# A change to a kernel

A Trainium2 kernel in raw Bass. Each change is traced through the code before it is run; then its result is given, and at the end why.

## The inputs

From the reference program:

~~~python
kernel_name = 'mk_gnn_preln_d4_gnn_r32_db1a64'
~~~

The reference program's inputs, by name, type and shape:

~~~text
x: float32 [3125, 256]
src: int32 [53125]
dst: int32 [53125]
edge_attr_3: float32 [53125, 3]
edge_type_3: int32 [53125]
edge_weight: float32 [53125]
node_type_4: int32 [3125]
L0_gnn_W: float32 [256, 256]
L0_gnn_b: float32 [256]
L0_gnn_W1: float32 [256, 256]
L0_gnn_b1: float32 [256]
L0_gnn_W2: float32 [256, 256]
L0_gnn_b2: float32 [256]
L1_gnn_W: float32 [256, 256]
L1_gnn_b: float32 [256]
L2_gnn_W_Q: float32 [3, 4, 8, 32, 32]
L2_gnn_W_K: float32 [3, 4, 8, 32, 32]
L2_gnn_W_V: float32 [3, 4, 8, 32, 32]
L2_gnn_W_E: float32 [3, 3, 8, 32, 32]
L2_gnn_mu: float32 [3, 8, 3]
L2_gnn_Wo: float32 [3, 256, 256]
L2_gnn_bo: float32 [3, 256]
L2_gnn_ln1_g: float32 [3, 256]
L2_gnn_ln1_b: float32 [3, 256]
L2_gnn_ln2_g: float32 [3, 256]
L2_gnn_ln2_b: float32 [3, 256]
L2_gnn_w1: float32 [3, 256, 1024]
L2_gnn_b1: float32 [3, 1024]
L2_gnn_w2: float32 [3, 1024, 256]
L2_gnn_b2: float32 [3, 256]
L2_gnn_out_g: float32 [256]
L2_gnn_out_b: float32 [256]
L3_gnn_W: float32 [256, 256]
L3_gnn_a_src: float32 [8, 32]
L3_gnn_a_dst: float32 [8, 32]
L3_gnn_edge_W: float32 [256, 3]
L3_gnn_edge_b: float32 [256]
L3_gnn_bias: float32 [256]
~~~

## The kernel

This version passes the check below. Parts that the changes do not touch are left out, as marked.

~~~python
import concourse.bass as bass
from concourse import mybir
from contextlib import ExitStack
F32 = mybir.dt.float32
I32 = mybir.dt.int32
U8 = mybir.dt.uint8
ALU = mybir.AluOpType
ACT = mybir.ActivationFunctionType
AX = mybir.AxisListType
P = 128
N = 3125
NB = 25
NP = NB * P
D = 256
H = 8
HD = D // H
# ... lines 17 to 25 left out
KT = 4
# ... lines 27 to 29 left out
U = 5
WT = 16
WP, WQ, WG = WT // 2, WT // 4, NT // WT
# ... lines 33 to 36 left out
SRC, DST = 0, 1
assert NPR % (2 * GP) == 0 and NB % U == 0 and T % 22 == 0 and NT % WT == 0 and NT % 4 == 0 and CH <= P
def wait(eng, sem, value):
    if isinstance(value, int) and value <= 0:
        return
    eng.wait_ge(sem, value)
    if not isinstance(value, int):
        eng.nop(nofuse=True)
def at(tensor, index):
    if isinstance(index, int):
        return tensor[:, index, :]
    return tensor[:, bass.ds(index, 1), :].rearrange("p a b -> p (a b)")
def spread(ap, axis, count):
    shape = list(ap.shape)
    shape.insert(axis, count)
    return ap.unsqueeze(axis).broadcast_to(shape)
def load_blocks(nc, engine, c, first, count):
    _, blocks = nc.values_load_multi_w_load_instructions(
        c.block_i[0:1, bass.ds(first + GP, count)], engines=[engine], min_val=0, max_val=NB - 1,
        skip_runtime_bounds_check_because="the table of blocks holds none above NB - 1")
    return blocks
class Stage:
# ... lines 59 to 70 left out
    def sb(self, name, shape, dt=F32):
        return self.stack.enter_context(self.nc.sbuf_tensor(f"{self.name}_{name}", shape, dt))
    def ps(self, name, shape, dt=F32):
        return self.stack.enter_context(self.nc.psum_tensor(f"{self.name}_{name}", shape, dt))
    def sem(self, name):
        self.sems.append(self.stack.enter_context(self.nc.semaphore(f"{self.name}_{name}")))
        return self.sems[-1]
# ... lines 78 to 81 left out
        filled, counted, made = st.sem("filled"), st.sem("counted"), st.sem("made")
        count_i, turns_i = st.sb("count_i", [P, P], I32), st.sb("turns_i", [P, NPR], I32)
        part_i, eighth_i = st.sb("part_i", [P, 1], I32), st.sb("eighth_i", [P, 1], I32)
        part, eighth, within = (st.sb(x, [P, 1]) for x in ("part", "eighth", "within"))
        split = st.sem("split")
        block = st.block()
        @block.gpsimd
        def _(pool):
            pool.memset(c.ident[:, :], 0.0).then_inc(filled, 1)
            pool.memset(c.ones[:, :], 1.0).then_inc(filled, 1)
            pool.memset(c.blank[:, :], 0.0)
            pool.iota(count_i[:, :], pattern=[[1, P]], base=0, channel_multiplier=0)
            pool.iota(turns_i[:, :], pattern=[[1, NPR]], base=0, channel_multiplier=0)
            pool.iota(part_i[:, :], pattern=[[1, 1]], base=0, channel_multiplier=1).then_inc(counted, 1)
            pool.wait_ge(filled, 2)
            pool.affine_select(out=c.ident[:, :], in_=c.ident[:, :], compare_op=ALU.not_equal, fill=1.0, base=0,
                               pattern=[[-1, P]], channel_multiplier=1)
# ... lines 99 to 120 left out
        cleared, landed, packed, counted, summed, stored = (
            st.sem(x) for x in ("cleared", "landed", "packed", "counted", "summed", "stored"))
        block = st.block()
        whole = E // T
        cut = whole // 16 * 16
# ... lines 126 to 163 left out
        def _(pe):
            pe.wait_ge(counted, NB + 1)
            pe.matmul(total[:, :], c.ones[:, :], less[:, :], start=True, stop=True).then_inc(summed, 1)
def pair_tables(st, c):
    size, size_i, nothing = st.sb("size", [P, NB]), st.sb("size_i", [P, NB], I32), st.sb("nil", [P, NB])
    offset, step = st.sb("offset", [P, NB + 1]), st.sb("step", [P, NB + 1])
    reached, stepped = st.sb("reached", [P, NPR, NB + 1]), st.sb("stepped", [P, NPR, NB + 1])
    start = st.sb("start", [P, NPR])
    done, tables_ready = st.sem("done"), st.sem("tables_ready")
    def steps(dve):
        count = [0]
        def then(instruction):
            count[0] += 1
            instruction.then_inc(done, 1)
            dve.wait_ge(done, count[0])
# ... lines 179 to 203 left out
        _, starts = nc.values_load_multi_w_load_instructions(
            c.start_i[0:1, i:i + K], engines=[mybir.EngineType.SP], min_val=0, max_val=E,
            skip_runtime_bounds_check_because="the table of starts holds none above E")
# ... lines 207 to 217 left out
        sums, turned = st.ps("sums", [NB, P]), st.ps("turned", [P, NB])
        total = st.sb("total", [NB, P])
        split, marked, hot, used, tallied, flipped = (
            st.sem(x) for x in ("split", "marked", "hot", "used", "tallied", "flipped"))
        landed, blanked = st.sem("landed"), st.sem("blanked")
        tabulate, tables_ready = pair_tables(st, c)
        block = st.block()
        @block.sync
        def _(sp):
            for k in range(KT):
                sp.dma_start(c.sum_rows[k].rearrange("(p t) f -> p (t f)", p=P), c.blank[:, :]).then_inc(blanked, 16)
            sp.wait_ge(tables_ready, 1)
            fetch_pairs(nc, sp, c, landed)
            sp.wait_ge(landed, 16 * NPR)
            sp.wait_ge(blanked, 16 * KT)
# ... lines 233 to 259 left out
        def _(pe):
            for g in range(T // C):
                wait(pe, hot, g + 1)
                for k in range(C):
                    t = g * C + k
                    last = pe.matmul(sums[:, :], highs[g % 2][:, k, :], lows[g % 2][:, k, :], start=t == 0,
                                     stop=t == T - 1)
                last.then_inc(used, 1)
            pe.wait_ge(tallied, 1)
            pe.transpose(turned[:, :], total[:, :], c.ident[0:NB, 0:NB]).then_inc(flipped, 1)
# ... lines 270 to 272 left out
        safe, rooted = st.sem("safe"), st.sem("rooted")
        full, seen = st.sb("full", [P, NB]), st.sb("seen", [P, NB])
        block = st.block()
        @block.vector
        def _(dve):
            dve.tensor_scalar(full[:, :], degree, 1.0, None, ALU.add).then_inc(safe, 1)
            dve.wait_ge(safe, 1)
            dve.memset(degree, 0.0)
            dve.tensor_scalar(seen[:, :], full[:, :], 0.0, None, ALU.is_gt)
            dve.tensor_scalar(full[:, :], full[:, :], 1e-30, None, ALU.max).then_inc(safe, 1)
            dve.wait_ge(safe, 2)
            dve.reciprocal(full[:, :], full[:, :]).then_inc(safe, 1)
            dve.wait_ge(rooted, 1)
            dve.tensor_tensor(c.dinv[:, o, :], c.dinv[:, o, :], seen[:, :], ALU.mult)
        @block.scalar
        def _(act):
            act.wait_ge(safe, 3)
            act.activation(c.dinv[:, o, :], full[:, :], ACT.Sqrt).then_inc(rooted, 1)
def load_pairs(nc, c):
    with Stage(nc, "meta") as st:
        done = st.sem("done")
# ... lines 294 to 305 left out
        flipped, keyed, placed, split, clipped_ready, filled, stored = (
            st.sem(x) for x in ("flipped", "keyed", "placed", "split", "clipped_ready", "filled", "stored"))
        block = st.block()
# ... lines 309 to 324 left out
            def then(instruction):
                count[0] += 1
                instruction.then_inc(done, 1)
                dve.wait_ge(done, count[0])
# ... lines 329 to 386 left out
        def _(act):
            for f in range(4):
                last = act.activation(fields[:, f, :, :], c.raw[:, :, :, 4 + f], ACT.Copy)
            last.then_inc(split, 1)
def normalize(nc, c, name, source, target, relu=False, gain=None, bias=None, add_to=None):
    with Stage(nc, name) as st:
        stats = st.sb("stats", [P, NB, 6])
        mean, var, gap = st.sb("mean", [P, NB]), st.sb("var", [P, NB]), st.sb("gap", [P, NB])
        scaled = [st.sb(f"scaled{s}", [P, D]) for s in range(U)]
        done, safe, rooted, counted = st.sem("done"), st.sem("safe"), st.sem("rooted"), st.sem("counted")
        centered, gained, biased, ended = (st.sem(x) for x in ("centered", "gained", "biased", "ended"))
        block = st.block()
# ... lines 399 to 401 left out
            def then(instruction):
                count[0] += 1
                instruction.then_inc(done, 1)
                dve.wait_ge(done, count[0])
# ... lines 406 to 447 left out
        def _(act):
            act.wait_ge(safe, 1)
            act.activation(gap[:, :], var[:, :], ACT.Sqrt).then_inc(rooted, 1)
# ... lines 451 to 468 left out
def linear(nc, c, name, source, weights, columns, finish, after=None):
    with Stage(nc, name) as st:
        here, here_ready = [st.sb(f"here{s}", [P, D]) for s in range(2)], st.sem("here_ready")
        turned = [st.sb(f"turned{s}", [P, 2, P]) for s in range(2)]
        flips = [st.ps(f"flips{s}", [P, 2, P]) for s in range(2)]
        product = [st.ps(f"product{s}", [P, columns]) for s in range(2)]
        flipped, turned_ready, product_ready, product_free = (
            st.sem(x) for x in ("flipped", "turned_ready", "product_ready", "product_free"))
        stored = st.sem("stored")
        block = st.block()
# ... lines 479 to 481 left out
            def flip(t, s):
                wait(pe, here_ready, t + 1)
                for k in range(2):
                    last = pe.transpose(flips[s][:, k, :], here[s][:, k * P:(k + 1) * P], c.ident[:, :])
                last.then_inc(flipped, 1)
# ... lines 487 to 515 left out
        def _(dve):
            def end(t, s):
                wait(dve, product_ready, t + 1)
                finish(dve, t, s, product[s]).then_inc(product_free, 1)
            each_block(dve, end)
        if after is not None:
            @block.sync
            def _(sp):
                sp.wait_ge(product_free, NB + 2)
                after(sp, stored)
def two_layers(nc, c, name, source, w1, b1, chunks, func, w2, finish):
    with Stage(nc, name) as st:
        here, here_ready = [st.sb(f"here{s}", [P, D]) for s in range(2)], st.sem("here_ready")
        turned = [st.sb(f"turned{s}", [P, 2, P]) for s in range(2)]
        hidden = [st.sb(f"hidden{s}", [P, chunks, P]) for s in range(2)]
        flips = st.ps("flips", [P, 2, P])
        before = [st.ps(f"before{s}", [P, chunks, P]) for s in range(2)]
        product = [st.ps(f"product{s}", [P, D]) for s in range(2)]
        flipped, turned_ready, before_ready, hidden_ready, product_ready, product_free = (
            st.sem(x) for x in ("flipped", "turned_ready", "before_ready", "hidden_ready", "product_ready",
                                "product_free"))
        block = st.block()
# ... lines 538 to 540 left out
            def flip(t, s):
                wait(pe, here_ready, t + 1)
                wait(pe, turned_ready, t + 1)
                for k in range(2):
                    last = pe.transpose(flips[:, k, :], here[s][:, k * P:(k + 1) * P], c.ident[:, :])
                last.then_inc(flipped, 1)
# ... lines 547 to 553 left out
            def down(t, s):
                wait(pe, hidden_ready, t + 1)
                wait(pe, product_free, t + 1)
                for j in range(chunks):
                    last = pe.matmul(product[s][:, :], hidden[s][:, j, :], w2[:, j, :], start=j == 0,
                                     stop=j == chunks - 1)
                last.then_inc(product_ready, 1)
# ... lines 561 to 573 left out
        def _(act):
# ... lines 575 to 577 left out
            def through(t, s):
                wait(act, before_ready, t + 1)
                for j in range(chunks):
                    last = act.activation(hidden[s][:, j, :], before[s][:, j, :], func, bias=b1[:, j:j + 1])
                last.then_inc(hidden_ready, 1)
# ... lines 583 to 590 left out
        def _(dve):
            def end(t, s):
                wait(dve, product_ready, t + 1)
                finish(dve, t, s, product[s]).then_inc(product_free, 1)
            each_block(dve, end)
def spread_sum(nc, c, name):
    ring, hots = 4, 3
    with Stage(nc, name) as st:
# ... lines 599 to 610 left out
        cleared, lowered, identical, spare, hot_ready, same_ready, repeated, moved, row_ready, counted = (
            st.sem(x) for x in ("cleared", "lowered", "identical", "spare", "hot_ready", "same_ready", "repeated",
                                "moved", "row_ready", "counted"))
        mixed_ready, taken, turned, packed, message_ready, delivered = (
# ... lines 615 to 618 left out
        block = st.block()
# ... lines 620 to 638 left out
        def _(sp):
            def load_wide(g):
                if g < WG:
                    wait(sp, repeated, (g - 1) * WQ)
                    wait(sp, same_ready, (g - 1) * WQ)
                    own = c.source_rows[g * WT:(g + 1) * WT, :].rearrange("(a t) e -> a (t e)", a=1)
# ... lines 645 to 648 left out
            for n in range(quads):
                own = slice(n * 4 * P, (n + 1) * 4 * P)
# ... lines 651 to 656 left out
            for s in range(2):
                for stored in (hot_stored, turn_stored):
                    sp.wait_ge(stored[s], 16 * (quads // 2))
        @block.vector
        def _(dve):
            def mark(n):
                wait(dve, mixed_ready, n - hots + 1)
                wait(dve, packed, n - hots + 1)
                dve.tensor_tensor(hot[n % hots][:, :, :], spread(c.count[:, :], 1, 4),
                                  spread(c.local[:, 4 * n:4 * n + 4], 2, P), ALU.is_equal).then_inc(hot_ready, 1)
# ... lines 667 to 679 left out
            def move(n):
                own = slice(4 * n, 4 * n + 4)
# ... lines 682 to 684 left out
            def place(n):
                own = slice(4 * n, 4 * n + 4)
                dve.wait_ge(moved, n + 1)
                dve.tensor_tensor(row_of[:, own], repeats[:, own], c.source[:, own], ALU.add).then_inc(row_ready, 1)
            def tally(j, b):
                dve.wait_ge(turned, j + 1)
                wait(dve, counted, j)
                to = c.degree[:, bass.ds(b, 1)]
                dve.tensor_tensor(to, to, number[:, j:j + 1], ALU.add).then_inc(counted, 1)
# ... lines 694 to 712 left out
        def _(act):
            def deliver(n):
                for i in range(2):
# ... lines 716 to 718 left out
                    act.activation(rows[n % ring][:, 2 * i:2 * i + 2, :], message[n % 2][:, 2 * i:2 * i + 2, :], ACT.Copy
                                   ).then_inc(delivered, 1)
            for n in range(quads):
                act.wait_ge(mixed_ready, n + 1)
                wait(act, message_ready, 2 * (n - 1))
                act.activation(share[n % 2][:, :, :], mixed[n % 2][:, :, 0, :], ACT.Copy).then_inc(taken, 1)
                if n >= 2:
                    act.wait_ge(turn_stored[n % 2], 16 * (n // 2))
                for i in range(2):
                    j = 2 * n + i
                    act.activation(turn8[n % 2][:, 2 * i * P:2 * (i + 1) * P].rearrange("p (u e) -> p u e", u=2),
                                   mixed[n % 2][:, 2 * i:2 * i + 2, 1, :], ACT.Copy, accum_out=number[:, j:j + 1]
                                   ).then_inc(turned, 1)
# ... lines 732 to 736 left out
                act.activation(hot8[n % 2][:, :], hot[n % hots][:, :, :].rearrange("p u n -> p (u n)"), ACT.Copy
# ... lines 738 to 740 left out
        def _(pe):
            def mix(n):
# ... lines 743 to 745 left out
                wait(pe, turned, 2 * (n - 1))
# ... lines 747 to 750 left out
            def send(n, b):
                pe.wait_ge(taken, n + 1)
                for i in range(2):
                    wait(pe, delivered, 2 * (n - 2) + i + 1)
                    for k in range(2):
                        u = 2 * i + k
                        last = pe.matmul(message[n % 2][:, u, :], share[n % 2][:, u, :], at(c.q, b[i])[:, 0:D],
                                         start=True, stop=True)
                    last.then_inc(message_ready, 1)
            pe.wait_ge(identical, 1)
            mix(0)
            for n in range(quads):
                if n % 4 == 0:
                    blocks = load_blocks(nc, mybir.EngineType.PE, c, 2 * n, 8)
# ... lines 765 to 786 stand in the diff
            def then(instruction):
# ... lines 788 to 803 stand in the diff
        rows = [st.sb(f"rows{s}", [P, 4, D]) for s in range(ring)]
        hot = [st.sb(f"hot{s}", [P, 4, P]) for s in range(hots_held)]
        sums = [st.ps(f"sums{s}", [P, 512]) for s in range(held)]
        fields = [st.sb(f"fields{s}", [4, WT, P]) for s in range(2)]
        code = [st.sb(f"code{s}", [P, 4, D]) for s in range(2)]
        code_ps = [st.ps(f"code_ps{s}", [P, 2, D]) for s in range(2)]
        landed = [st.sem(f"landed{s}") for s in range(ring)]
        hot_ready, sums_ready, added, cleared, coded, code_ready = (
            st.sem(x) for x in ("hot_ready", "sums_ready", "added", "cleared", "coded", "code_ready"))
        code_stored, fields_landed = ([st.sem(f"{x}{s}") for s in range(2)] for x in ("code_stored", "fields"))
        block = st.block()
        @block.gpsimd
        def _(pool):
            for n in range(NT // 4):
                wait(pool, sums_ready, 2 * (n - ring + 1))
                for u in range(4):
                    t = 4 * n + u
                    pool.indirect_dma_start(rows[n % ring][:, u, :], None, table,
                                            bass.IndirectOffsetOnAxis(ap=c.index[:, t:t + 1], axis=0)
# ... lines 823 to 826 left out
        def _(dve):
            def mark(n):
                wait(dve, sums_ready, 2 * (n - hots_held + 1))
                dve.tensor_tensor(hot[n % hots_held][:, :, :], spread(c.count[:, :], 1, 4),
                                  spread(c.local[:, 4 * n:4 * n + 4], 2, P), ALU.is_equal).then_inc(hot_ready, 1)
            def add(j, b):
# ... lines 833 to 837 left out
                to = at(target, b)[:, 0:D]
                dve.tensor_tensor(to, to, sums[j % held][:, 0:D], ALU.add).then_inc(added, 1)
            def shift(j):
# ... lines 841 to 843 left out
                dve.scalar_tensor_tensor(code[j // 2 % 2][:, j % 2 * 2:j % 2 * 2 + 2, :], code_ps[j % 2][:, :, :],
                                         0.0, spread(offset, 1, 2), ALU.max, ALU.add).then_inc(code_ready, 1)
# ... lines 846 to 900 left out
def fetch(nc, name, copies):
    with Stage(nc, name) as st:
        landed = st.sem("landed")
        block = st.block()
        @block.sync
        def _(sp):
            for to, source in copies:
                sp.dma_start(to, source).then_inc(landed, 16)
            sp.wait_ge(landed, 16 * len(copies))
def attend(nc, c, name, table, width, values, typed, spare=()):
    index_of = c.typed_index if typed else c.index[:, :]
    held, codes = 3, 4
    with Stage(nc, name) as st:
# ... lines 914 to 919 left out
        turned = [st.sb(f"turned{k}", [P, 4, P]) for k in range(2)]
# ... lines 921 to 928 left out
        gap, fall, diag = st.sb("gap", [H, 1]), st.sb("fall", [H, 1]), st.sb("diag", [H, H])
# ... lines 930 to 937 left out
        if not typed:
            code = [st.sb(f"code{k}", [P, 4, D]) for k in range(codes)]
            code_landed = [st.sem(f"code_landed{k}") for k in range(codes)]
            summed, joined = st.sem("summed"), st.sem("joined")
        landed = [st.sem(f"landed{s}") for s in range(ring)]
# ... lines 943 to 952 left out
        block = st.block()
# ... lines 954 to 967 left out
        def _(sp):
# ... lines 969 to 976 left out
            def load_pens(n):
                wait(sp, zz_ready, n - 1)
                wait(sp, shrink_ready, n - 2)
                own = c.mask_rows[n * WT:(n + 1) * WT, 0:4 * P]
# ... lines 981 to 998 left out
        def _(dve):
            def product(n, q):
# ... lines 1001 to 1106 left out
            for n in range(WG + 1):
                m = n - 1
                more, chain, tail = n < WG, m >= 0, m >= 1
                if chain:
                    blocks = load_blocks(nc, mybir.EngineType.DVE, c, max(m - 1, 0) * WP, 2 * WP if tail else WP)
                    before, now = blocks[0:WP], blocks[-WP:]
# ... lines 1113 to 1178 left out
        def _(act):
# ... lines 1180 to 1193 left out
            def drop(m):
                if m >= 1:
                    wait(act, gap_ready, m)
                    act.activation(fall[:, :], gap[:, :], ACT.Exp, scale=c.linked[:, m:m + 1]).then_inc(fall_ready, 1)
# ... lines 1198 to 1218 left out
        def _(pe):
            def ask(n, q, b):
                quad = n * WQ + q
                wait(pe, turned_ready, quad + 1)
# ... lines 1223 to 1251 left out
            def unflatten(m):
# ... lines 1253 to 1257 left out
                pe.transpose(below_ps, zz[:, :], c.ident[:, :]).then_inc(below_ready, 1)
# ... lines 1259 to 1289 left out
                total(m, 4)
                total(m, 5)
            for j in range(6, WP):
                total(WG - 1, j)
class Buffers:
    pass
def matrix(w):
    return w.rearrange("(k p) n -> p k n", p=P)
def row(v, n):
# ... lines 1299 to 1309 stand in the diff
            return dve.tensor_scalar(at(c.q, t)[:, 0:D], product[:, :], c.dinv[:, SRC, bass.ds(t, 1)] if not
# ... lines 1311 to 1328 stand in the diff
        block = st.block()
        @block.vector
        def _(dve):
            count = [0]
            def then(instruction):
                count[0] += 1
                instruction.then_inc(done, 1)
                dve.wait_ge(done, count[0])
            then(dve.tensor_tensor(c.h[:, :, :], c.acc[:, :, 0:D], c.q[:, :, 0:D], ALU.add))
            then(dve.tensor_tensor(c.h[:, :, :], c.h[:, :, :], spread(c.dinv[:, DST, :], 2, D), ALU.mult))
            then(dve.tensor_tensor(c.h[:, :, :], c.h[:, :, :], spread(bias[:, :], 1, NB), ALU.add))
            then(dve.tensor_scalar(c.h[:, :, :], c.h[:, :, :], 0.0, None, ALU.max))
# ... lines 1341 to 1357 stand in the diff
    types, kinds = a["L2_gnn_W_Q"].shape[1], a["L2_gnn_W_E"].shape[1]
    table = c.kv_rows.rearrange("(y n) w -> n y w", y=kinds)
    parts = 2 + kinds
    with Stage(nc, f"qkv{layer}") as st:
        weights = st.sb("weights", [P, H, parts, HD])
        with Stage(nc, f"fold{layer}") as sf:
            wk, wk_t = sf.sb("wk", [P, H, HD]), sf.sb("wk_t", [HD, H, P])
            we, scale = sf.sb("we", [HD, H, kinds, HD]), sf.sb("scale", [HD, H, kinds])
            flips, folded = sf.ps("flips", [HD, H, P]), sf.ps("folded", [P, 2, 512])
            landed, scaled, flipped, turned, folded_ready = (
                sf.sem(x) for x in ("landed", "scaled", "flipped", "turned", "folded_ready"))
# ... lines 1369 to 1371 left out
            def _(sp):
                for t in range(types):
                    r = slice(t * HD, (t + 1) * HD)
                    for to, name in ((weights[r, :, 0, :], "W_Q"), (weights[r, :, 1, :], "W_V"), (wk[r, :, :], "W_K")):
                        sp.dma_start(to, a[f"L2_gnn_{name}"][layer, t, :, :, :].rearrange("h d e -> d h e")
# ... lines 1377 to 1380 left out
                sp.dma_start(scale[:, :, :].rearrange("p h y -> p (h y)"),
# ... lines 1382 to 1385 left out
            def _(pe):
                pe.wait_ge(landed, 16 * copies)
                for h in range(H):
                    last = pe.transpose(flips[:, h, :], wk[:, h, :], c.ident[:, :])
                last.then_inc(flipped, 1)
                pe.wait_ge(turned, 1)
# ... lines 1392 to 1397 left out
            def _(dve):
                dve.wait_ge(landed, 16 * copies)
                dve.tensor_scalar(scale[:, :, :], scale[:, :, :], float(HD) ** -0.5, None, ALU.mult).then_inc(scaled, 1)
                dve.wait_ge(scaled, 1)
                dve.tensor_tensor(we[:, :, :, :], we[:, :, :, :], spread(scale[:, :, :], 3, HD), ALU.mult
                                  ).then_inc(scaled, 1)
                dve.wait_ge(flipped, 1)
                for k in range(2):
                    last = dve.tensor_copy(wk_t[:, 4 * k:4 * k + 4, :], flips[:, 4 * k:4 * k + 4, :])
                last.then_inc(turned, 1)
# ... lines 1408 to 1412 left out
        turned = [st.sb(f"turned{s}", [P, H, P]) for s in range(2)]
        key_rows = [st.sb(f"key_rows{s}", [P, kinds, D]) for s in range(2)]
        value_rows = [st.sb(f"value_rows{s}", [P, D]) for s in range(2)]
        flips = st.ps("flips", [P, H, P])
        product = [st.ps(f"product{s}", [P, 3, 512]) for s in range(2)]
        here_ready, flipped, turned_ready, product_ready, rows_ready, values_ready, kept = (
            st.sem(x) for x in ("here_ready", "flipped", "turned_ready", "product_ready", "rows_ready",
                                "values_ready", "kept"))
        stored = [st.sem(f"stored{s}") for s in range(2)]
        puts = 1 + kinds
        block = st.block()
# ... lines 1424 to 1442 left out
        def _(dve):
            def part(t, s):
                wait(dve, flipped, t - 1)
# ... lines 1446 to 1450 left out
            def end(t, s, i):
                wait(dve, product_ready, t + 1)
                wait(dve, stored[s], i * (16 * puts))
                for to, source in (pieces(s, 0, at(c.q, t)[:, 0:D].rearrange("p (h e) -> p h e", h=H)) +
                                   pieces(s, 1, value_rows[s][:, :].rearrange("p (h e) -> p h e", h=H))):
                    last = dve.tensor_copy(to, source)
                last.then_inc(values_ready, 1)
# ... lines 1458 to 1463 left out
        def _(act):
# ... lines 1465 to 1470 left out
            def end(t, s, i):
                wait(act, values_ready, t + 1)
                wait(act, stored[s], i * (16 * puts))
                for y in range(kinds):
                    for to, source in pieces(s, 2 + y, key_rows[s][:, y, :].rearrange("p (h e) -> p h e", h=H)):
                        last = act.activation(to, source, ACT.Copy)
                last.then_inc(rows_ready, 1)
            lagged(act, turn, end)
        @block.tensor
        def _(pe):
            def flip(t, s):
                wait(pe, here_ready, t + 1)
                wait(pe, turned_ready, t)
                for h in range(H):
                    last = pe.transpose(flips[:, h, :], here[s][:, h, :, :].rearrange("p y d -> p (y d)"),
                                        c.ident[:, :])
                last.then_inc(flipped, 1)
# ... lines 1488 to 1511 left out
def divide(nc, c, name, floor, finish):
    with Stage(nc, name) as st:
        total = st.sb("total", [P, NB * H])
        done = st.sem("done")
        block = st.block()
# ... lines 1517 to 1519 left out
            def then(instruction):
                count[0] += 1
                instruction.then_inc(done, 1)
                dve.wait_ge(done, count[0])
# ... lines 1524 to 1529 left out
def dense(nc, c, a, l, mask, follow):
    CN = NB // U
    kinds, types = a["L2_gnn_W_E"].shape[1], a["L2_gnn_W_Q"].shape[1]
    parts = 2 + kinds
    OUT, MLP, KEYS = range(3)
    steps = [(OUT, t) for t in range(2 * U)]
# ... lines 1536 to 1544 left out
    drawn = {}
    for i, (kind, t) in enumerate(steps):
# ... lines 1547 to 1552 left out
    with Stage(nc, f"L2d{l}") as st:
        wo, w1, w2 = st.sb("wo", [P, 2, D]), st.sb("w1", [P, 2, 4 * D]), st.sb("w2", [P, 8, D])
        b1, rows = st.sb("b1", [P, 8]), st.sb("rows", [P, 6, D])
        total = st.sb("total", [P, NB * H])
        turned = [st.sb(f"turned{s}", [P, 4, P]) for s in range(3)]
        hidden = [st.sb(f"hidden{s}", [P, 8, P]) for s in range(2)]
        stats = st.sb("stats", [P, 2 * U, 6])
        mean, var, gap = (st.sb(x, [P, 2 * U]) for x in ("mean", "var", "gap"))
        scaled, part = st.sb("scaled", [P, U, D]), st.sb("part", [P, 2, D])
        flips = [st.ps(f"flips{s}", [P, 4, P]) for s in range(2)]
        before = [st.ps(f"before{s}", [P, 4, P]) for s in range(2)]
        product = [st.ps(f"product{s}", [P, 512]) for s in range(2)]
        draft = [st.ps(f"draft{s}", [P, 512]) for s in range(2)]
        done, divided, moved, flipped, turned_ready, product_ready, product_free, before_ready, hidden_ready = (
            st.sem(x) for x in ("done", "divided", "moved", "flipped", "turned_ready", "product_ready",
                                "product_free", "before_ready", "hidden_ready"))
        mid, safe, rooted, centered, gained, first_ready, second_ready = (
            st.sem(x) for x in ("mid", "safe", "rooted", "centered", "gained", "first_ready", "second_ready"))
# ... lines 1571 to 1588 left out
        block = st.block()
        chunk_of_nodes = c.kept_rows.rearrange("(b p) d -> p b d", p=P)
        def own(g):
            return slice(g * U, (g + 1) * U)
# ... lines 1593 to 1636 left out
            def then(instruction):
                count[0] += 1
                instruction.then_inc(done, 1)
                dve.wait_ge(done, count[0])
# ... lines 1641 to 1807 left out
            def root(g):
                lo, hi = (0 if g + 1 < CN else U), (2 * U if g >= 1 else U)
                act.wait_ge(safe, g + 2)
                act.activation(gap[:, lo:hi], var[:, lo:hi], ACT.Sqrt).then_inc(rooted, 1)
# ... lines 1812 to 1876 left out
            def down(t):
                p = drawn[(MLP, t)]
                pe.wait_ge(hidden_ready, 2 * t + 2)
                wait(pe, product_free, p - 1)
                for j in range(8):
                    last = pe.matmul(product[p % 2][:, 0:D], hidden[t % 2][:, j, :], w2[:, j, :], start=j == 0,
                                     stop=j == 7)
                last.then_inc(product_ready, 1)
# ... lines 1885 to 1911 left out
        kind_i, kind = st.sb("kind_i", [P, NB], I32), st.sb("kind", [P, NB])
        cleared, landed, made = st.sem("cleared"), st.sem("landed"), st.sem("made")
        block = st.block()
        full = N // P * P
        @block.sync
        def _(sp):
            sp.wait_ge(cleared, 1)
            sp.dma_start(kind_i[:, 0:NB - 1], a["node_type_4"]).then_inc(landed, 16)
            sp.dma_start(kind_i[0:N - full, NB - 1:NB], a["node_type_4_rest"]).then_inc(landed, 16)
        @block.vector
        def _(dve):
            dve.memset(kind_i[:, :], 0).then_inc(cleared, 1)
            dve.wait_ge(landed, 32)
            dve.tensor_copy(kind[:, :], kind_i[:, :]).then_inc(made, 1)
            dve.wait_ge(made, 1)
            for y in range(mask.shape[1]):
                dve.tensor_scalar(mask[:, y, :], kind[:, :], float(y), None, ALU.is_equal)
# ... lines 1929 to 1931 left out
        block = st.block()
        @block.sync
        def _(sp):
            chip, dram = c.x[:, :, :], c.parked.rearrange("(b p) d -> p b d", p=P)
            sp.dma_start(*((chip, dram) if back else (dram, chip))).then_inc(moved, 16)
            sp.wait_ge(moved, 16)
# ... lines 1938 to 1958 left out
        part, mid = st.sb("part", [P, 2, D]), st.sem("mid")
# ... lines 1960 to 1963 left out
        def end(dve, t, s, product):
            dve.tensor_copy(at(c.h, t), product[:, :])
            dve.tensor_tensor(part[:, s, :], product[:, :], ends[:, :], ALU.mult).then_inc(mid, 1)
            wait(dve, mid, t + 1)
            return dve.tensor_reduce(at(top, t), part[:, s, :].rearrange("p (h d) -> p h d", h=H), AX.X, ALU.add)
# ... lines 1969 to 1977 left out
        bias = st.sb("bias", [P, D])
# ... lines 1979 to 1984 left out
def program(nc, a, out):
    c = Buffers()
    with ExitStack() as ctx:
        def sb(name, shape, dt=F32):
            return ctx.enter_context(nc.sbuf_tensor(name, shape, dt))
        c.ident, c.count = sb("ident", [P, P]), sb("count", [P, P])
        c.x = sb("x", [P, NB, D])
        c.dinv = sb("dinv", [P, 2, NB])
        c.degree, c.spare_row = sb("degree", [P, NB]), sb("spare_row", [P, 1])
# ... lines 1994 to 2000 left out
        c.source_rows = nc.dram_tensor("source_rows", [NT, P], F32, kind="Internal").ap()
        c.sum_rows = [nc.dram_tensor(f"sum_rows{k}", [NP + P, D], F32, kind="Internal").ap() for k in range(KT)]
        c.kv_rows = nc.dram_tensor("kv_rows", [3 * NP, 2 * D], F32, kind="Internal").ap()
        c.feature_rows = nc.dram_tensor("feature_rows", [NP, D + H], F32, kind="Internal").ap()
        c.parked = nc.dram_tensor("parked", [NP, D], F32, kind="Internal").ap()
        c.rows256 = nc.dram_tensor("rows256", [NP, D], F32, kind="Internal").ap()
        c.kept_rows = nc.dram_tensor("kept_rows", [NP, D], F32, kind="Internal").ap()
        c.mask_rows = nc.dram_tensor("mask_rows", [NT, 5 * P], F32, kind="Internal").ap()
# ... lines 2009 to 2012 left out
        with ExitStack() as prep:
            def psb(name, shape, dt=F32):
                return prep.enter_context(nc.sbuf_tensor(name, shape, dt))
            c.ones, c.blank = psb("ones", [P, P]), psb("blank", [P, (NP + P) // P * D])
            c.block, c.raw = psb("block", [P, NPR]), psb("raw", [CH, 2, PAIR, EF])
# ... lines 2018 to 2024 left out
        c.hold, c.acc = sb("hold", [P, NB * D]), sb("acc", [P, NB, VC])[:, :, :]
# ... lines 2026 to 2035 left out
        cleared, landed = st.sem("cleared"), st.sem("landed")
        block = st.block()
        @block.vector
        def _(dve):
            dve.memset(c.x[:, NB - 1, :], 0.0).then_inc(cleared, 1)
        @block.sync
        def _(sp):
            full = N // P * P
            sp.dma_start(c.x[:, 0:NB - 1, :], x[0:full, :].rearrange("(b p) d -> p b d", p=P)).then_inc(landed, 16)
            sp.wait_ge(cleared, 1)
            sp.dma_start(c.x[0:N - full, NB - 1, :], x[full:N, :]).then_inc(landed, 16)
            sp.wait_ge(landed, 32)
def store_nodes(nc, c, out):
    with Stage(nc, "store") as st:
        stored = st.sem("stored")
        block = st.block()
        @block.sync
        def _(sp):
            full = N // P * P
            sp.dma_start(out[0:full, :].rearrange("(b p) d -> p b d", p=P), c.x[:, 0:NB - 1, :]).then_inc(stored, 16)
            sp.dma_start(out[full:N, :], c.x[0:N - full, NB - 1, :]).then_inc(stored, 16)
            sp.wait_ge(stored, 32)
# ... lines 2058 to 2082 left out
~~~

## The check

Each version is built for the chip and then run in the instruction-level simulator with its race detector on. The run must end, and the outputs must be finite and agree with the reference within bounds. A version can fail by a data race, a semaphore race, a deadlock, NaN or inf, wrong values, a read of memory that it has not written, or a refusal by the build. The simulator fills memory that was never written with NaN and refuses most reads of bytes that still belong to an earlier tile. The race detector takes semaphore waits and drains, with what follows from them, as order. Queue order serves between TensorE's matmuls and transposes, except in the row-tile case below; on another engine it does not order a compute instruction's write after an earlier compute instruction's read, whatever the distance. It also counts as data races, when nothing orders them, two engines on one PSUM bank and 32-partition quadrant, reads included; two matmuls from different row tiles of one tiling mode into one bank and quadrant; and two Pool instructions in which different Q7 cores both read or both write the same 16 partitions, the cores being counted from each operand's start partition. A wait on an engine's compute instruction covers its earlier compute instructions. Most reads of SBUF or PSUM bytes last written under another tensor's name are refused, padding included.

## Change 1, to the kernel above

~~~diff
--- before.py
+++ after.py
@@ -765,22 +765,62 @@
                 if n + 1 < quads:
                     mix(n + 1)
                 send(n, blocks[2 * n % 8:2 * n % 8 + 2])
-def total_tables(nc, c, name, bias):
+def between_sums(nc, c, name, bias, w1, b1, w2, b2, w):
+    CN = NB // U
+    UP, NEXT = range(2)
+    steps = [(UP, t) for t in range(2 * U)]
+    for t in range(NB):
+        steps.append((NEXT, t))
+        if t + 2 * U < NB:
+            steps.append((UP, t + 2 * U))
+    drawn = {}
+    for i, step in enumerate(steps):
+        if step[0] == NEXT:
+            drawn[step] = len(drawn)
+        if i and steps[i - 1][0] == UP:
+            drawn[steps[i - 1]] = len(drawn)
     with Stage(nc, name) as st:
         others = [st.sb(f"other{k}", [P, NB, D])[:, :, :] for k in range(2)]
         parts = [c.h, c.acc[:, :, 0:D]] + others
-        landed = [st.sem(f"landed{g}") for g in range(NB // U)]
-        done = st.sem("done")
+        turned = [st.sb(f"turned{s}", [P, 2, P]) for s in range(3)]
+        hidden = [st.sb(f"hidden{s}", [P, 2, P]) for s in range(2)]
+        full, seen = st.sb("full", [P, NB]), st.sb("seen", [P, NB])
+        stats = st.sb("stats", [P, U, 6])
+        mean, var, gap, shift = (st.sb(x, [P, U]) for x in ("mean", "var", "gap", "shift"))
+        part = st.sb("part", [P, 2, D])
+        flips = [st.ps(f"flips{s}", [P, 512]) for s in range(2)]
+        before = [st.ps(f"before{s}", [P, 512]) for s in range(2)]
+        product = [st.ps(f"product{s}", [P, 512]) for s in range(2)]
+        landed = [st.sem(f"landed{g}") for g in range(CN)]
+        done, paired, summed, flipped, turned_ready, before_ready, hidden_ready, product_ready, product_free = (
+            st.sem(x) for x in ("done", "paired", "summed", "flipped", "turned_ready", "before_ready", "hidden_ready",
+                                "product_ready", "product_free"))
+        mid, safe, rooted, shifted, normed, counted, count_rooted, stored = (
+            st.sem(x) for x in ("mid", "safe", "rooted", "shifted", "normed", "counted", "count_rooted", "stored"))
         block = st.block()
+        table = c.rows256.rearrange("(b p) d -> p b d", p=P)
+        def own(g):
+            return slice(g * U, (g + 1) * U)
         @block.sync
         def _(sp):
-            for g in range(NB // U):
+            for g in range(CN):
                 for k in range(KT):
-                    sp.dma_start(parts[k][:, g * U:(g + 1) * U, :],
+                    sp.dma_start(parts[k][:, own(g), :],
                                  c.sum_rows[k][g * U * P:(g + 1) * U * P, :].rearrange("(b p) d -> p b d", p=P)
                                  ).then_inc(landed[g], 16)
-            for g in range(NB // U):
-                sp.wait_ge(landed[g], 16 * KT)
+            for g in range(CN):
+                sp.wait_ge(product_free, drawn[(NEXT, own(g).stop - 1)] + 1)
+                sp.dma_start(table[:, own(g), :], c.q[:, own(g), 0:D]).then_inc(stored, 16)
+            sp.wait_ge(stored, 16 * CN)
+        @block.gpsimd
+        def _(pool):
+            for g in range(CN):
+                pool.wait_ge(landed[g], 16 * KT)
+                pool.tensor_tensor(others[0][:, own(g), :], others[0][:, own(g), :], others[1][:, own(g), :], ALU.add
+                                   ).then_inc(paired, 1)
+                pool.wait_ge(paired, 2 * g + 1)
+                pool.tensor_tensor(others[0][:, own(g), :], others[0][:, own(g), :], c.q[:, own(g), 0:D], ALU.add
+                                   ).then_inc(paired, 1)
         @block.vector
         def _(dve):
             count = [0]
@@ -788,16 +828,151 @@
                 count[0] += 1
                 instruction.then_inc(done, 1)
                 dve.wait_ge(done, count[0])
-            for g in range(NB // U):
-                own = slice(g * U, (g + 1) * U)
-                to, one, two, three = (x[:, own, :] for x in parts)
+            def count_edges():
+                then(dve.tensor_scalar(full[:, :], c.degree[:, :], 1.0, None, ALU.add))
+                dve.tensor_scalar(seen[:, :], full[:, :], 0.0, None, ALU.is_gt)
+                then(dve.tensor_scalar(full[:, :], full[:, :], 1e-30, None, ALU.max))
+                dve.reciprocal(full[:, :], full[:, :]).then_inc(counted, 1)
+            def add_tables(g):
                 dve.wait_ge(landed[g], 16 * KT)
-                dve.tensor_tensor(two, two, three, ALU.add)
-                then(dve.tensor_tensor(to, to, one, ALU.add))
-                then(dve.tensor_tensor(two, two, c.q[:, own, 0:D], ALU.add))
-                then(dve.tensor_tensor(to, to, two, ALU.add))
-                then(dve.tensor_tensor(to, to, spread(c.dinv[:, SRC, own], 2, D), ALU.mult))
-                then(dve.tensor_tensor(to, to, spread(bias[:, :], 1, U), ALU.add))
+                then(dve.tensor_tensor(c.h[:, own(g), :], c.h[:, own(g), :], c.acc[:, own(g), 0:D], ALU.add))
+                dve.wait_ge(paired, 2 * g + 2)
+                then(dve.tensor_tensor(c.h[:, own(g), :], c.h[:, own(g), :], others[0][:, own(g), :], ALU.add))
+                for t in range(g * U, (g + 1) * U):
+                    dve.scalar_tensor_tensor(c.h[:, t, :], c.h[:, t, :], c.dinv[:, SRC, t:t + 1], bias, ALU.mult, ALU.add
+                                             ).then_inc(summed, 1)
+            def add_up(t):
+                i = drawn[(UP, t)]
+                dve.wait_ge(product_ready, i + 1)
+                dve.tensor_tensor(part[:, t % 2, :], product[i % 2][:, 0:D], b2, ALU.add).then_inc(mid, 1)
+                dve.wait_ge(mid, t + 1)
+                dve.tensor_tensor(c.x[:, t, :], c.x[:, t, :], part[:, t % 2, :], ALU.add).then_inc(product_free, 1)
+            def measure(g):
+                dve.wait_ge(product_free, drawn[(UP, own(g).stop - 1)] + 1)
+                for k in range(U):
+                    last = dve.bn_stats(stats[:, k, :], c.x[:, g * U + k, :])
+                then(last)
+                wait(dve, normed, g * U)
+                then(dve.tensor_tensor(mean[:, :], stats[:, :, 1], stats[:, :, 4], ALU.add))
+                then(dve.tensor_tensor(gap[:, :], stats[:, :, 1], stats[:, :, 4], ALU.subtract))
+                then(dve.tensor_scalar(mean[:, :], mean[:, :], -0.5, None, ALU.mult))
+                then(dve.tensor_tensor(gap[:, :], gap[:, :], gap[:, :], ALU.mult))
+                then(dve.tensor_tensor(var[:, :], stats[:, :, 2], stats[:, :, 5], ALU.add))
+                then(dve.tensor_scalar(var[:, :], var[:, :], 1.0 / D, 1e-5, ALU.mult, ALU.add))
+                then(dve.scalar_tensor_tensor(var[:, :], gap[:, :], 0.25, var[:, :], ALU.mult, ALU.add))
+                dve.reciprocal(var[:, :], var[:, :]).then_inc(safe, 1)
+            def shift_mean(g):
+                dve.wait_ge(rooted, g + 1)
+                dve.tensor_tensor(shift[:, :], mean[:, :], gap[:, :], ALU.mult).then_inc(shifted, 1)
+            def scale_next(t):
+                i = drawn[(NEXT, t)]
+                dve.wait_ge(product_ready, i + 1)
+                dve.tensor_scalar(c.q[:, t, 0:D], product[i % 2][:, 0:D], c.dinv[:, DST, t:t + 1], None, ALU.mult
+                                  ).then_inc(product_free, 1)
+            count_edges()
+            add_tables(0)
+            add_tables(1)
+            for t in range(U):
+                add_up(t)
+            measure(0)
+            for t in range(U, 2 * U - 1):
+                if t == U + 1:
+                    shift_mean(0)
+                if t == U + 2:
+                    add_tables(2)
+                add_up(t)
+            dve.wait_ge(count_rooted, 1)
+            then(dve.tensor_tensor(c.dinv[:, DST, :], c.dinv[:, DST, :], seen[:, :], ALU.mult))
+            for t in range(NB):
+                g, s = t // U, t % U
+                scale_next(t)
+                if t + 2 * U - 1 < NB:
+                    add_up(t + 2 * U - 1)
+                if s == 0 and g + 1 < CN:
+                    measure(g + 1)
+                if s == 1 and g + 1 < CN:
+                    shift_mean(g + 1)
+                if s == 3 and g + 3 < CN:
+                    add_tables(g + 3)
+        @block.scalar
+        def _(act):
+            def drain(i):
+                act.wait_ge(flipped, i + 1)
+                if i >= 3:
+                    kind, t = steps[i - 3]
+                    if kind == UP:
+                        act.wait_ge(before_ready, t + 1)
+                    if kind == NEXT:
+                        act.wait_ge(product_ready, drawn[(NEXT, t)] + 1)
+                act.activation(turned[i % 3][:, :, :], flips[i % 2][:, 0:2 * P].rearrange("p (k e) -> p k e", k=2), ACT.Copy
+                               ).then_inc(turned_ready, 1)
+            def through(t):
+                act.wait_ge(before_ready, t + 1)
+                if t >= 2:
+                    act.wait_ge(product_ready, drawn[(UP, t - 2)] + 1)
+                for j in range(2):
+                    last = act.activation(hidden[t % 2][:, j, :], before[t % 2][:, j * P:(j + 1) * P], ACT.Relu,
+                                          bias=b1[:, j:j + 1])
+                last.then_inc(hidden_ready, 1)
+            def root(g):
+                act.wait_ge(safe, g + 1)
+                act.activation(gap[:, :], var[:, :], ACT.Sqrt).then_inc(rooted, 1)
+                act.wait_ge(shifted, g + 1)
+                for k in range(U):
+                    act.activation(c.h[:, g * U + k, :], c.x[:, g * U + k, :], ACT.Relu, bias=shift[:, k:k + 1],
+                                   scale=gap[:, k:k + 1]).then_inc(normed, 1)
+            act.wait_ge(counted, 1)
+            act.activation(c.dinv[:, DST, :], full[:, :], ACT.Sqrt).then_inc(count_rooted, 1)
+            drain(0)
+            for i, (kind, t) in enumerate(steps):
+                if i + 1 < len(steps):
+                    drain(i + 1)
+                if kind == UP:
+                    through(t)
+                    if t == U + 1:
+                        root(0)
+                if kind == NEXT and t % U == 1 and t // U + 1 < CN:
+                    root(t // U + 1)
+        @block.tensor
+        def _(pe):
+            def flip(i):
+                kind, t = steps[i]
+                wait(pe, turned_ready, i - 1)
+                pe.wait_ge(summed if kind == UP else normed, t + 1)
+                for k in range(2):
+                    last = pe.transpose(flips[i % 2][:, k * P:(k + 1) * P], c.h[:, t, k * P:(k + 1) * P], c.ident[:, :])
+                last.then_inc(flipped, 1)
+            def work(i):
+                kind, t = steps[i]
+                pe.wait_ge(turned_ready, i + 1)
+                if kind == UP:
+                    wait(pe, hidden_ready, t - 1)
+                    for j in range(2):
+                        for k in range(2):
+                            last = pe.matmul(before[t % 2][:, j * P:(j + 1) * P], w1[:, k, j * P:(j + 1) * P],
+                                             turned[i % 3][:, k, :], start=k == 0, stop=k == 1)
+                    last.then_inc(before_ready, 1)
+                if kind == NEXT:
+                    p = drawn[(NEXT, t)]
+                    wait(pe, product_free, p - 1)
+                    for k in range(2):
+                        last = pe.matmul(product[p % 2][:, 0:D], turned[i % 3][:, k, :], w[:, k, :], start=k == 0,
+                                         stop=k == 1)
+                    last.then_inc(product_ready, 1)
+            def down(t):
+                p = drawn[(UP, t)]
+                pe.wait_ge(hidden_ready, t + 1)
+                wait(pe, product_free, p - 1)
+                for j in range(2):
+                    last = pe.matmul(product[p % 2][:, 0:D], hidden[t % 2][:, j, :], w2[:, j, :], start=j == 0, stop=j == 1)
+                last.then_inc(product_ready, 1)
+            flip(0)
+            for i, (kind, t) in enumerate(steps):
+                if i + 1 < len(steps):
+                    flip(i + 1)
+                work(i)
+                if i and steps[i - 1][0] == UP:
+                    down(steps[i - 1][1])
 def gather_sum(nc, c, name, table, target, encode, offset):
     ring, hots_held, held = 8, 3, 3
     with Stage(nc, name) as st:
@@ -1299,11 +1474,12 @@
     return v.rearrange("(a n) -> a n", a=1)[:, :].broadcast_to([P, n])
 def layer0(nc, c, a):
     with Stage(nc, "L0") as st:
-        w, w1, w2 = (st.sb(x, [P, 2, D]) for x in ("w", "w1", "w2"))
+        w, w1, w2, next_w = (st.sb(x, [P, 2, D]) for x in ("w", "w1", "w2", "next_w"))
         b, b2 = st.sb("b", [P, D]), st.sb("b2", [P, D])
         b1 = st.sb("b1", [P, 2])
         fetch(nc, "L0w", [(w[:, :, :], matrix(a["L0_gnn_W"])), (w1[:, :, :], matrix(a["L0_gnn_W1"])),
-                          (w2[:, :, :], matrix(a["L0_gnn_W2"])), (b[:, :], row(a["L0_gnn_b"], D)),
+                          (w2[:, :, :], matrix(a["L0_gnn_W2"])), (next_w[:, :, :], matrix(a["L1_gnn_W"])),
+                          (b[:, :], row(a["L0_gnn_b"], D)),
                           (b2[:, :], row(a["L0_gnn_b2"], D)), (b1[:, :], a["L0_gnn_b1"])])
         normalize(nc, c, "L0n", c.x, c.h, relu=True)
         def scale(dve, t, s, product):
@@ -1311,18 +1487,7 @@
                                      isinstance(t, int) else c.dinv[:, SRC, t:t + 1], None, ALU.mult)
         linear(nc, c, "L0p", c.h, w, D, scale)
         spread_sum(nc, c, "L0s")
-        total_tables(nc, c, "L0d", b)
-        inverse_root(nc, c, "L0r", c.degree[:, :], DST)
-        with Stage(nc, "L0o") as so:
-            part, mid = so.sb("part", [P, 2, D]), so.sem("mid")
-            def end(dve, t, s, product):
-                dve.tensor_tensor(part[:, s, :], product[:, :], b2[:, :], ALU.add).then_inc(mid, 1)
-                wait(dve, mid, t + 1)
-                return dve.tensor_tensor(at(c.x, t), at(c.x, t), part[:, s, :], ALU.add)
-            two_layers(nc, c, "L0m", c.h, w1, b1, 2, ACT.Relu, w2, end)
-def store_table(sp, stored, c):
-    sp.dma_start(c.rows256.rearrange("(b p) d -> p b d", p=P), c.q[:, :, 0:D]).then_inc(stored, 16)
-    sp.wait_ge(stored, 16)
+        between_sums(nc, c, "L0m", b[:, :], w1, b1, w2, b2[:, :], next_w)
 def degree_scale(nc, c, name, bias):
     with Stage(nc, name) as st:
         done = st.sem("done")
@@ -1341,17 +1506,12 @@
             then(dve.tensor_tensor(c.x[:, :, :], c.x[:, :, :], c.h[:, :, :], ALU.add))
 def layer1(nc, c, a):
     with Stage(nc, "L1") as st:
-        w, b = st.sb("w", [P, 2, D]), st.sb("b", [P, D])
+        b = st.sb("b", [P, D])
         encode, offset = st.sb("encode", [4, D]), st.sb("offset", [P, D])
-        fetch(nc, "L1w", [(w[:, :, :], matrix(a["L1_gnn_W"])), (b[:, :], row(a["L1_gnn_b"], D)),
+        fetch(nc, "L1w", [(b[:, :], row(a["L1_gnn_b"], D)),
                           (encode[0:3, :], a["L3_gnn_edge_W"]),
                           (encode[3:4, :], a["L3_gnn_edge_b"].rearrange("(a n) -> a n", a=1)),
                           (offset[:, :], row(a["L3_gnn_a_dst"].rearrange("h d -> (h d)"), D))])
-        normalize(nc, c, "L1n", c.x, c.h, relu=True)
-        def scale(dve, t, s, product):
-            return dve.tensor_scalar(at(c.q, t)[:, 0:D], product[:, :], c.dinv[:, DST, bass.ds(t, 1)] if not
-                                     isinstance(t, int) else c.dinv[:, DST, t:t + 1], None, ALU.mult)
-        linear(nc, c, "L1p", c.h, w, D, scale, after=lambda sp, stored: store_table(sp, stored, c))
         gather_sum(nc, c, "L1s", c.rows256, c.acc, encode[:, :], offset[:, :])
         degree_scale(nc, c, "L1d", b)
 def queries_keys_values(nc, c, a, layer, mask):
~~~

### Trace

1. Hunks in order.
- `total_tables` becomes `between_sums`. It adds a `steps`/`drawn` schedule, SBUF `turned` x3, `hidden` x2, `full`, `seen`, `stats`, `mean`, `var`, `gap`, `shift`, `part`, six one-bank PSUM tensors and about 17 semaphores.
- SP loads the tables and stores `c.q` to `rows256`. Pool adds two tables and `c.q`.
- DVE counts edges, sums tables, finishes UP products, measures and scales. ACT drains flips, applies Relu and normalizes. PE flips and multiplies.
- `layer0` adds `next_w`, then drops `inverse_root`, `two_layers` and `store_table`.
- `layer1` drops `w`, `normalize` and `linear`.

2. Schedule. NB=25, U=5. Steps 0..9 are UP0..UP9, step 10 is NEXT0, 11 is UP10, 12 is NEXT1, up to 39 UP24, 40 NEXT15, 41 NEXT16 and 49 NEXT24. `drawn` gives UP0..UP8 = 0..8, NEXT0 = 9, UP9 = 10, NEXT1 = 11, UP10 = 12, NEXT15 = 39, UP24 = 40, NEXT16 = 41, NEXT24 = 49. PE does `work(i)`, then `down` of the preceding UP, which is the same order. DVE runs `add_up` 0..8, then `scale_next(t)` (9+2t) and `add_up(t+9)` (10+2t) to t=15, then scales alone from 41. Counts of `product_ready` and `product_free` therefore agree with the indices.

3. Can a product bank be overwritten early? Draw p waits `product_free` >= p-1, so draw p-2 is released. In `add_up` the increment sits on the addition to `c.x`, after the PSUM read whose `mid` was waited on. Draw 12 needs 11, which `add_up(9)` supplies. PE and DVE thus use opposite banks.

4. `flips[i % 2]`: `flip(i)` waits `turned_ready` >= i-1, meaning drain i-2 is done. `turned[i % 3]`: `drain(i)` waits for step i-3. For i=7 that is UP4, `before_ready` >= 5; for i=13 it is NEXT0, `product_ready` >= 10. Work i-3 has finished reading in both cases. `before[t % 2]`: work UP t waits `hidden_ready` >= t-1, so `through(t-2)` is done. `hidden[t % 2]`: `through(t)` waits for `down(t-2)`.

5. Accumulation in `before`: j=0 opens and closes before j=1 starts in the same bank. The Trainium skill's PSUM page says a first matmul clears bits, not data, so the j=0 columns survive. Each output has 128 or 256 columns, and six banks fit in eight.

6. Does start-up deadlock? ACT after UP6 enters `root(0)`, having done `drain(7)`. That needs `flip(7)`, with `summed` >= 8 from `add_tables(1)` and `turned_ready` >= 6; both are met. `safe` >= 1 comes from `measure(0)` after `add_up(4)`. DVE reaches `shift_mean(0)` after `add_up(5)`, which needs `down(5)` at PE step 6. That needs `through(5)` and `turned_ready` >= 7, both issued by ACT earlier. ACT then posts `rooted`, DVE posts `shifted`, and ACT posts `normed` 1..5. `flip(10)` needs `normed` >= 1, so it runs.

7. Middle trip. `root(1)` follows ACT step 12. `drain(13)` needs UP11's flip, with `summed` >= 12 from `add_tables(2)`, issued at DVE t=7 of the second loop. `measure(1)` runs at t=0 and waits `product_free` >= 11 and `normed` >= 5. DVE then needs draws 11 and 12 before `shift_mean(1)`; PE step 12 supplies them from `drain(12)` and `through(10)`, both before `root(1)`. The loop is open. UP15 needs `add_tables(3)` at t=3, and UP20 needs `add_tables(4)` at t=8; both precede their flips at steps NEXT5 and NEXT10.

8. Last trips. `measure(4)` at t=15 waits `product_free` >= 41 after `add_up(24)`, and `normed` >= 20 from `root(3)` at NEXT11. `root(4)` at NEXT16 first drains step 42, NEXT17, which needs `normed` >= 18. `shift_mean(4)` at t=16 needs draw 41 only. NEXT20 then finds its input. No UP is left without `down`, since the last step is NEXT.

9. Statistics hazards. Could `measure(g+1)` overwrite `gap` while ACT reads it as scale? `wait(dve, normed, g * U)` stands ahead of the `mean` and `gap` writes, and `shift` is rewritten later still. ACT's own read of `gap` after its Sqrt is held by `shifted`, which follows `rooted`. `stats` is rewritten after its readers were each waited on through `then`. `mean` is read by `shift_mean` and rewritten after the wait on `bn_stats`, which covers it.

10. `part[t % 2]` read-then-write on DVE: the `mid` wait of t-1 covers the `c.x` addition of t-2, issued earlier. That closes the distance-two reuse.

11. `c.h` reuse. ACT writes `c.h` of group g after `safe`, which follows `add_up` of all five blocks, hence their flips. Flip NEXT waits `normed`, flip UP waits `summed`. `c.x` blocks read by ACT were finished by the wait in `measure`, and later additions go to other blocks.

12. `c.q`. Pool reads group g before posting `paired` 2g+2. DVE overwrites block t only after `add_tables` of its group waited for that count. SP stores a group after `product_free` passes its last NEXT, for example 18 for group 0 (NEXT4 = 17). `wait_ge(stored, 16 * CN)` counts 80 in full, so L1's gather follows landed data.

13. Tables. Each `landed[g]` is waited on only at 64, all four DMAs; partial counts are never used. Pool touches SBUF only, each core its own partitions, and its in-place second add waits `paired` 2g+1.

14. Degree. `full` is degree+1, clamped, inverted, rooted by ACT after `counted`, then multiplied by `seen` after `count_rooted`. One doubt: `seen` reads `full` and the next instruction rewrites `full` in place with no wait between. By the stated rule this write after a read looks unordered. The retained `inverse_root` has that identical pair of instructions, same operand, in a version that passed, so the pair is evidently accepted; it is a residual rather than a new pattern. The `memset(degree, 0.0)` is dropped. The printed lines show a later use of degree only in `tally`, inside `spread_sum`, which has already run; any use in left-out lines cannot be judged.

15. Arithmetic. `mean` becomes minus the mean. `var` is (M2a+M2b)/D + 1e-5 + 0.25 times the squared gap, then its reciprocal and Sqrt. Relu(x*gap + shift) matches a normalization without gain. The old eps is in left-out lines. The multiplier in `scale_next` is DST, as in the removed `scale`. The table sum times dinv SRC plus bias equals the two old operations.

16. Legality and space. Scale and bias are [P, 1] pointers, DVE takes one PSUM input at most, and Pool none. `next_w` is fetched before use. Growth is 2 KiB for `next_w` and about 8 KiB inside this stage; the total cannot be formed, but the larger stage `dense` holds far more of its own scratch.

17. Forecast. No deadlock, bank conflict or miscount has been found. The riskiest new access is `gap`, shared by DVE and ACT across groups, closed by `wait(dve, normed, g * U)`. The remaining doubts are the `seen`/`full` pair, the unseen eps and the total of SBUF. A pass is expected.

Verdict before the run: it passes the check (chance of passing: 86 in 100).

### Result

The version passed the check. It also gave the right result on a Trainium2 chip.

## Why change 1 passed

A near version deadlocked:

~~~text
DeadlockException: Deadlock detected!
simulate(): machine quiescent with 18 timeline(s) still parked — deadlock:
  core 0 I-15528: parked on SemWait { wait: SyncWait { sync_type: semaphore, id: 186, ant_name: Some("L0m_product_free"), wait_mode: sem_ge_imm, wait_value: Some(18), wait_reg: None }, receive_overhead_ns: 0 }
  core 0 I-15700: parked on SemWait { wait: SyncWait { sync_type: semaphore, id: 185, ant_name: Some("L0m_product_ready"), wait_mode: sem_ge_imm, wait_value: Some(14), wait_reg: None }, receive_overhead_ns: 7 }
[cut]
~~~

From that version to this one:

~~~diff
--- before.py
+++ after.py
@@ -891,5 +891,5 @@
                 if s == 0 and g + 1 < CN:
                     measure(g + 1)
-                if s == 2 and g + 1 < CN:
+                if s == 1 and g + 1 < CN:
                     shift_mean(g + 1)
                 if s == 3 and g + 3 < CN:
~~~

The tight place is the handoff between `shift_mean(1)` on DVE and `root(1)` on ACT. ACT enters `root(1)` at step 12 (NEXT1), having issued `drain(13)`, and stops at `act.wait_ge(shifted, g + 1)`, value 2. Until then it issues no `drain(14)`, which NEXT2 needs.

In this version `if s == 1 and g + 1 < CN:` calls `shift_mean(1)` after `scale_next(1)` (draw 11) and `add_up(10)` (draw 12). PE makes both at its step 12, from `drain(12)` and `through(10)`, which ACT issues before `root(1)`. So `shifted` reaches 2.

The near version calls it at `s == 2`, behind `scale_next(2)`. That waits for draw 13, NEXT2, so `product_ready` >= 14, the value in the message. The instruction parked there is likely `scale_next(2)`. NEXT2 is step 14 and needs `drain(14)`, behind `root(1)`, which needs `shifted`: a cycle. SP is parked on `product_free` >= 18, the store of group 0, as a consequence.

The rule comes from the code: each engine issues its own program in order, so a wait may not stand ahead of the work that meets it through another engine. The message confirms the two parked values; the `shifted` wait is likely in the cut part.

The trace in hindsight. The forecast was right. Step 7 decided it: it placed `drain(12)` and `through(10)`, from which PE makes draws 11 and 12, before `root(1)`, the exact point where the near version locks.

Step 1's "about 17 semaphores" is loose: the stage makes 5 + 9 + 8 = 22, of which 6, `landed` and `done`, were there before, so 16 are added. It is false in step 1 that `layer0` drops `store_table`: that is a separate function, and its one printed call stood in `layer1`. Step 16 is unsupported: "the larger stage `dense` holds far more of its own scratch"; its printed SBUF tensors come to 47,272 bytes per partition, against 58,768 in `between_sums`. Its left-out lines cannot be counted.

Step 14 leaned on the same `seen`/`full` pair passing before, and on left-out uses of degree; step 15 left eps unseen. The pass settles these and the space for the check; the chip run also gave the right result.

To carry over. When two engines exchange results inside a software pipeline, check at each handoff that everything the signalling engine waits for earlier in its program was issued by the other engine before its own wait; here one block later was a deadlock.
